# A change to a kernel

A Trainium2 kernel in raw Bass. Each change is traced through the code before it is run; then its result is given, and at the end why.

## The inputs

From the reference program:

~~~python
kernel_name = 'mk_prb_d1_jaxref_r4_607e33'
_drawn_inputs = setup_inputs
def setup_inputs(seed: int=0):
    np.random.seed(seed)
    _w = jnp.asarray
    def _L0_attn_setup():
        import jax, jax.numpy as jnp
        import numpy as np
        EMBED_DIM = 256
        NUM_HEADS = 16
        HEAD_DIM = EMBED_DIM // NUM_HEADS
        SCALING = HEAD_DIM ** (-0.5)
        key = jax.random.key(seed)
        k1, k2, k3, k4, k5 = jax.random.split(key, 5)
        B, S, E, H = (2, 512, EMBED_DIM, NUM_HEADS)
        x = jax.random.normal(k1, (B, S, E), dtype=jnp.float32)
        W_A = jax.random.normal(k2, (H, E), dtype=jnp.float32) * E ** (-0.5)
        W_V = jax.random.normal(k3, (E, E), dtype=jnp.float32) * E ** (-0.5)
        W_O = jax.random.normal(k4, (E, E), dtype=jnp.float32) * E ** (-0.5)
        b_O = jax.random.normal(k5, (E,), dtype=jnp.float32) * 0.01
        return {'x': x, 'W_A': W_A, 'W_V': W_V, 'W_O': W_O, 'b_O': b_O}
    _L0_attn_in = _L0_attn_setup()
    def _L0_ffn_setup():
        import jax, jax.numpy as jnp
        import numpy as np
        B, S, D, E, K = (4, 512, 256, 8, 2)
        H = 4 * D
        key = jax.random.key(seed)
        k0, k1, k2, k3 = jax.random.split(key, 4)
        x = jax.random.normal(k0, (B, S, D), dtype=jnp.float32)
        router_w = jax.random.normal(k1, (E, D), dtype=jnp.float32) * 0.02
        w1 = jax.random.normal(k2, (E, H, D), dtype=jnp.float32) * 0.02
        w2 = jax.random.normal(k3, (E, D, H), dtype=jnp.float32) * 0.02
        return {'x': x, 'router_w': router_w, 'w1': w1, 'w2': w2}
    _L0_ffn_in = _L0_ffn_setup()
    _d = {'L0_attn_x': _L0_attn_in['x'], 'L0_attn_W_A': _L0_attn_in['W_A'], 'L0_attn_W_V': _L0_attn_in['W_V'], 'L0_attn_W_O': _L0_attn_in['W_O'], 'L0_attn_b_O': _L0_attn_in['b_O'], 'L0_ffn_router_w': _L0_ffn_in['router_w'], 'L0_ffn_w1': _L0_ffn_in['w1'], 'L0_ffn_w2': _L0_ffn_in['w2']}
    _x0 = _d['L0_attn_x']
    _d['L0_attn_x'] = jax.random.normal(jax.random.fold_in(jax.random.key(seed), 1), (4, 1024, 256), dtype=_x0.dtype)
    del _x0
    return _d
def setup_inputs(seed=0):
    import zlib
    import numpy as np
    out = dict(_drawn_inputs(seed))
    spreads = {}
    factors = {'L0_attn_W_A': 2.862, 'L0_attn_b_O': 5.825}
    for name, (base, spread) in spreads.items():
        noise = np.random.default_rng([zlib.crc32(name.encode()), seed]).standard_normal(out[name].shape)
        drawn = base * np.exp(spread * noise) if base else spread * noise
        out[name] = jnp.asarray(drawn.astype(out[name].dtype))
    for name, factor in factors.items():
        out[name] = (out[name] * factor).astype(out[name].dtype)
    return out
~~~

## The kernel

This version passes the check below. Parts that the changes do not touch are left out, as marked.

~~~python
from contextlib import ExitStack
import concourse.bass as bass
from concourse import mybir
F32 = mybir.dt.float32
F16 = mybir.dt.float16
BF16 = mybir.dt.bfloat16
I32 = mybir.dt.int32
U32 = mybir.dt.uint32
ALU = mybir.AluOpType
ACT = mybir.ActivationFunctionType
AX = mybir.AxisListType
P = 128
B, S, D = 4, 1024, 256
NH, HD = 16, 16
NE, H = 8, 1024
TOK = B * S
NT = TOK // P
NJ = S // P
KD = D // P
KH = H // P
NP = 32
TS = 256
NTILE = (2 * TOK) // TS + NE - 1
NCOL = NTILE * TS // P
ROW = D + NE
PADROWS = 2 * P
NZ = S + P
HG = NH // NJ
NU = B * NJ
SH = 6
MAYBE = NU + NJ - SH
PC = 2
PIECE = 1024
NPIECE = NE * 4
PRE = 4
KB = 16
NBLK = 2 * NT // KB
NPAIR = NT // 2
BIG = 1e30
SCALE = float(HD) ** -0.5
EPS = 1e-5
C_ID, C_S, C_PAD, C_KEY, C_E = 0, P, P + NTILE, P + NTILE + NCOL, P + NTILE + NCOL + NE
C_F = C_E + NE
C_UT, C_ONE, C_NI = 0, P, 2 * P
C_B = 3 * P
C_TOK, C_IA, C_IR = 0, 2 * NT, 2 * NT + NCOL * KB
C_H = C_IR + P * KB
def build(nc, x, wlz, wvT, woT, b_o, w1T, w2T, const_f, const_b, const_h, zeros, out):
    x_g = x.rearrange("(b t p) d -> t p b d", p=P, t=NJ)
    x_cp = x.rearrange("(b a r) d -> b a (r d)", a=P, b=B)
    out_b = out[0:TOK, :].rearrange("(b a r) d -> b a (r d)", a=P, b=B)
    out_pair = out[0:TOK, :].rearrange("(g t p) d -> g p t d", p=P, t=2)
    w1_v = w1T.rearrange("e (k p) h -> e k p h", p=P)
    w2_v = w2T.rearrange("e (f c p) d -> e f p c d", p=P, f=2)
    with ExitStack() as ctx:
        xn_dram = nc.dram_tensor("xn_table", [TOK + PADROWS, ROW], F32).ap()
        z_dram = nc.dram_tensor("z_reversed", [B, NJ, HG, 2, NZ], BF16).ap()
        v_dram = nc.dram_tensor("v_halves", [P, 2 * NH * NJ * HD], BF16).ap()
        xn_g = xn_dram[0:TOK, :].rearrange("(b t p) d -> t p b d", p=P, t=NJ)
        xn_w8 = xn_dram[0:TOK, :].rearrange("(b t p) d -> p t b d", p=P, t=NJ)
        cursor = [16512]
        def sb(name, shape, dt, zone=None):
            size = 4 if dt in (F32, I32, U32) else 2
            for n in shape[1:]:
                size *= n
            c = cursor if zone is None else zone
            t = nc.alloc_sbuf_tensor_at(name, shape, dt, offset=c[0])
            c[0] += (size + 31) // 32 * 32
            return t
        w1_at = cursor[0]
        w1s = sb("w1s", [P, NE, 2, KD, H], BF16)
        w2_at = cursor[0]
        w2s = sb("w2s", [P, NE, KH, 2 * D], BF16)
        EXP = 2 * KD * H * 2
        xnT = sb("xnT", [P, NPAIR, 2 * D], F32, [w1_at + 4 * EXP])
        vtmp = sb("v_split3", [P, 2, NH, NJ, HD], BF16, [w1_at + 3 * EXP])
        ch = sb("const_h", [P, C_H], F16, [w1_at + 2 * EXP])
        xw = sb("x_normed", [P, NT, D], F32, [w2_at + 3 * EXP])
        zone = [w2_at + 3 * EXP]
        ohr = sb("onehot_r", [P, 2, P, KB], F16, zone)
        oha = sb("onehot_a", [P, 2, NCOL, KB], F16, zone)
        ohv = sb("onehot_v", [P, 2, NCOL, KB], F16, zone)
        ge = sb("tile_ge", [P, 2, NTILE, NE], F32, zone)
        idf = sb("list_f", [P, 2, NCOL], F32, zone)
        stage = [sb(f"w_stage{i}", [P, PIECE], F32, [w2_at + at * EXP + half * EXP // 2])
# ... lines 86 to 88 left out
        zone = [cursor[0]]
        vs = sb("v_split", [P, 3, 2, NH, NJ, HD], BF16)
        av = sb("attn_conv", [P, 3, 2, NH * HD, NJ // 2], F32, zone)
        assert zone[0] == cursor[0]
        zone = [cursor[0]]
        at = sb("attn_rows", [P, 4, D], F32, zone)
        y = sb("y", [P, 2, D], F32, zone)
        bo = sb("b_o", [P, D], F32, zone)
        xs = sb("x_sorted", [P, 2, 2, ROW], F32, zone)
        wo = sb("w_o", [P, KD, D], F32, zone)
        xT = sb("xT_split", [P, 2, KD, TS], BF16, zone)
        act = sb("gelu", [P, 2, 2 * TS], F32, zone)
        gh = sb("gelu_hi", [P, KH, TS], BF16, zone)
        gl_at = zone[0]
        gl = sb("gelu_lo", [P, KH, TS], BF16, zone)
        main_end = zone[0]
        zone = [cursor[0]]
# ... lines 106 to 109 left out
        t8 = sb("route_t8", [P, NT, NE], F32, zone)
# ... lines 111 to 123 left out
        zone = [gl_at]
# ... lines 125 to 145 left out
        tei = sb("tile_place", [P, NTILE + 1], I32)
        idt = sb("list", [P, NCOL], U32)
        g8 = sb("gate8", [P, 2, NE], F32)
        gate = sb("gate", [P, 2], F32)
        assert cursor[0] <= nc.sbuf_usable_end, (cursor[0], nc.sbuf_usable_end)
        bank = [ctx.enter_context(nc.psum_tensor(f"bank{i}", [P, 512], F32)) for i in range(4)]
        psz = ctx.enter_context(nc.psum_tensor("bank45", [P, 2, 512], F32))
        bank6 = ctx.enter_context(nc.psum_tensor("bank6", [P, 512], F32))
        bank7 = ctx.enter_context(nc.psum_tensor("bank7", [P, 512], F32))
        ps_t = (bank[0], bank[1], bank6, bank7)
        ps_lg = (bank[2], bank[3])
        ps_v = ps_t
        ps_cnt = bank[2][:, 0:2 * NE]
        ps_list = bank[2][:, P:P + NCOL]
        ps_h = [bank[0], bank[1], bank[2], bank[0]]
        ps_c = bank[3][:, 0:HG * P].rearrange("p (i c) -> p i c", c=HG * HD)
        ps_y = [psz[:, 0, 0:D], psz[:, 1, 0:D]]
        ps_x = bank6
        ps_ot, ps_o = bank7[:, 0:D], bank7[:, D:2 * D]
        ident = cf[:, C_ID:C_ID + P]
        def sems(text):
            return [ctx.enter_context(nc.semaphore(n)) for n in text.split()]
        cf_in, cb_in, ch_in, wcat_in, wv_in, wo_in, pads_out, x_out, xn_out, z_out, w8_out = sems(
            "cf_in cb_in ch_in wcat_in wv_in wo_in pads_out x_out xn_out z_out w8_out")
# ... lines 170 to 172 left out
        g_in = sems("g_in0 g_in1")
        v3_moved, acc_out = sems("v3_moved acc_out")
        consts_done, zpad_done, stats_done, aggr_done, std_done, rstd_done, coef_done, xn_done = sems(
            "consts_done zpad_done stats_done aggr_done std_done rstd_done coef_done xn_done")
# ... lines 177 to 179 left out
        ztp_done, zmax_done, zneg_done, zexp_done, zrec_done, zhi_done, zsplit_done = sems(
            "ztp_done zmax_done zneg_done zexp_done zrec_done zhi_done zsplit_done")
        route, rsub_done, route_exp, mask_done, gates_done, cnt_done, order_done = sems(
            "route rsub_done route_exp mask_done gates_done cnt_done order_done")
        cols_done, ohv_done, rows_done, listmm_done, list_done, tiles_done = sems(
            "cols_done ohv_done rows_done listmm_done list_done tiles_done")
        xtp_done, xhi_done, xlo_done, g1_done, gelu_done, glo_done, g2_done, y_done = sems(
            "xtp_done xhi_done xlo_done g1_done gelu_done glo_done g2_done y_done")
        g8_done, gate_done, conv_done, aoevac_done, aotp_done, aoT_done, wo_done, at_done = sems(
            "g8_done gate_done conv_done aoevac_done aotp_done aoT_done wo_done at_done")
        def evac_wait(eng, i):
            if i % 4 == 3:
                eng.wait_ge(evac_dve, i // 4 + 1)
            else:
                eng.wait_ge(evac_act, i - i // 4 + 1)
        def w_piece(place, q):
            if q < 2:
                return w1s[:, place, 0, q], w1s[:, place, 1, q], lambda s: s[:, :]
            half = w2s[:, place, (q - 2) * KH // 2:(q - 1) * KH // 2]
            return half[:, :, 0:D], half[:, :, D:2 * D], lambda s: s[:, :].rearrange("p (c d) -> p c d", d=D)
        def v_place(b):
            return vtmp if b == B - 1 else vs[:, b % (B - 1)]
        def acc_before(n):
            return 2 * n + min(max(n - 2, 0), NU) // 2
        def conv_at(n):
            if n < 4:
                return [PC + 2 * n, PC + 2 * n + 1]
            return [n + SH] if n + SH < NU else []
        def proj_at(n):
            if n < 4:
                return [0, 1] if n == 3 else []
            return [n - 2] if n - 2 < NU else []
        def for_tiles(eng, run):
            def units(n):
                run(n, [divmod(u, NJ) for u in conv_at(n)], [divmod(u, NJ) for u in proj_at(n)])
            for n in range(MAYBE):
                units(n)
            eng.wait_ge(tiles_done, 1)
            used = eng.value_load(tei[0:1, NTILE:NTILE + 1], min_val=2 * TOK // TS, max_val=NTILE)
            for n in range(MAYBE, NTILE):
                with eng.If(used > n):
                    units(n)
        block = ctx.enter_context(nc.Block())
        @block.sync
        def _(sp):
            def x_load(g):
                sp.dma_start(xw[:, B * g:B * (g + 1), :], x_g[g]).then_inc(x_in[g], 16)
            x_load(0)
            sp.dma_start(cf[:, :], const_f).then_inc(cf_in, 16)
            x_load(1)
            sp.dma_start(wcat[:, :, :], wlz.rearrange("(k p) n -> p k n", p=P)).then_inc(wcat_in, 16)
            for g in range(2, NJ):
                x_load(g)
            sp.dma_start(wv[:, :, :], wvT.rearrange("(k p) n -> p k n", p=P)).then_inc(wv_in, 16)
            sp.dma_start(cb[:, :], const_b).then_inc(cb_in, 16)
            sp.dma_start(ch[:, :], const_h).then_inc(ch_in, 16)
            for g in range(NJ):
                sp.wait_ge(xn_done, B * (g + 1))
                sp.dma_start(xn_g[g, :, :, 0:D], xw[:, B * g:B * (g + 1), :]).then_inc(xn_out, 16)
            sp.dma_start(xn_dram[TOK:TOK + PADROWS, :], zeros).then_inc(pads_out, 16)
            sp.dma_start(out[TOK:TOK + PADROWS, :], zeros[:, 0:D]).then_inc(pads_out, 16)
            sp.wait_ge(gates_done, 1)
            for j in range(NJ):
                sp.dma_start(xn_w8[:, j, :, D:ROW], t8[:, B * j:B * (j + 1), :]).then_inc(w8_out, 16)
            def load_piece(c):
                e = sp.value_load(e8i[0:1, 2, c // 4:c // 4 + 1], min_val=0, max_val=NE - 1)
                if c > PRE:
                    sp.wait_ge(wlo_done, c)
                _hi, _lo, view = w_piece(c // 4, c % 4)
                src = w1_v[e, c % 4] if c % 4 < 2 else w2_v[e, c % 4 - 2]
                sp.dma_start(view(stage[min(c, PRE)]), src).then_inc(stage_in[min(c, PRE)], 16)
            def toeplitz(u):
                src = z_dram[u // NJ, u % NJ]
                src = bass.AP(src.tensor, src.offset, [[1, P], [NZ, HG * 2], [1, S]])
                sp.dma_start(tz[:, u % 2].rearrange("p h l s -> p (h l) s"), src).then_inc(T_in[u % 2], 16)
            sp.wait_ge(order_done, 1)
            for c in range(PRE):
                load_piece(c)
            sp.wait_ge(zsplit_done, 1)
            for b in range(B):
                sp.dma_start(z_dram[b].rearrange("u h l s -> (u h) l s"), zhl[NP * b:NP * b + NH, :, :]
                             ).then_inc(z_out, 16)
            sp.wait_ge(z_out, 16 * B)
            for u in range(2):
                toeplitz(u)
            load_piece(PRE)
            sp.wait_ge(list_done, 1)
            sp.dma_start(wo[:, :, :], woT.rearrange("(k p) n -> p k n", p=P)).then_inc(wo_in, 16)
            sp.dma_start(bo[:, :], b_o.partition_broadcast(P)).then_inc(wo_in, 16)
            sp.wait_ge(vlo_done, NPAIR)
            sp.dma_start(v_dram[:, :], vtmp[:, :, :, :, :].rearrange("p l h j d -> p (l h j d)")
                         ).then_inc(v3_moved, 16)
            def reload(u):
                if u + 2 < NU:
                    sp.wait_ge(conv_done, u + 1)
                    toeplitz(u + 2)
            for u in range(PC):
                reload(u)
            for n in range(MAYBE):
                if 0 < n and n + PRE < NPIECE:
                    load_piece(n + PRE)
                for u in conv_at(n):
                    reload(u)
                if n == NJ + 1:
                    sp.wait_ge(aotp_done, NJ)
                    sp.wait_ge(v3_moved, 16)
                    sp.dma_start(vs[:, 0].rearrange("p l h j d -> p (l h j d)"),
                                 v_dram[:, :]).then_inc(v3_moved, 16)
        @block.gpsimd
        def _(pool):
            nc.gpsimd.memset(zhl[:, :, S:NZ], 0.0).then_inc(zpad_done, 1)
            for q in range(B):
                pool.wait_ge(x_in[2 * q + 1], 16)
                nc.gpsimd.dma_start(out_b[q], x_cp[q]).then_inc(x_out, 16)
            def gather(n):
                for m in range(2):
                    nc.gpsimd.indirect_dma_start(
                        out=xs[:, n % 2, m, :], out_offset=None, in_=xn_dram[:, :],
                        in_offset=bass.IndirectOffsetOnAxis(ap=idt[:, 2 * n + m:2 * n + m + 1], axis=0),
                    ).then_inc(g_in[n % 2], 16)
            def tile(n, convs, projs):
                ahead = acc_before(n)
                if n + 2 < NTILE:
                    pool.wait_ge(gate_done, n + 1)
                    pool.wait_ge(xtp_done, n + 1)
                    gather(n + 2)
                if projs and projs[-1][1] % 2 == 1:
                    add_rows(*projs[-1], ahead)
                    ahead = ahead + 1
                for m in range(2):
                    pool.wait_ge(y_done, 2 * n + m + 1)
                    if n == 0:
                        pool.wait_ge(x_out, 16 * B)
                    if m == 0 and n > 0:
                        pool.wait_ge(acc_out, 16 * ahead)
                    nc.gpsimd.indirect_dma_start(
                        out=out[:, :], out_offset=bass.IndirectOffsetOnAxis(
                            ap=idt[:, 2 * n + m:2 * n + m + 1], axis=0),
                        in_=y[:, m, :], in_offset=None, compute_op=ALU.add,
                    ).then_inc(acc_out, 16)
                if n >= MAYBE - 1:
                    pool.wait_ge(acc_out, 16 * acc_before(n + 1))
            def add_rows(b, j, ahead):
                pool.wait_ge(at_done, NJ * b + j + 1)
                pool.wait_ge(acc_out, 16 * ahead)
                k = (j - 1) % 4
                nc.gpsimd.dma_start(out_pair[(NJ // 2) * b + j // 2], at[:, k:k + 2, :],
                                    accum_op=ALU.add).then_inc(acc_out, 16)
            pool.wait_ge(xn_out, 16 * NJ)
            pool.wait_ge(w8_out, 16 * NJ)
            pool.wait_ge(pads_out, 32)
            pool.wait_ge(z_out, 16 * B)
            pool.wait_ge(list_done, 1)
            gather(0)
            gather(1)
            for_tiles(pool, tile)
        @block.scalar
        def _(a):
            def std_of(g):
                a.wait_ge(aggr_done, B * (g + 1))
                nc.scalar.activation(std[:, B * g:B * (g + 1)], mv[:, B * g:B * (g + 1), 1], ACT.Sqrt,
                                     bias=eps[:, :]).then_inc(std_done, 1)
            def norm(t):
                if t % B == 0:
                    a.wait_ge(coef_done, t // B + 1)
                nc.scalar.activation(xw[:, t, :], xw[:, t, :], ACT.Identity, bias=nmr[:, t:t + 1],
                                     scale=rstd[:, t:t + 1]).then_inc(xn_done, 1)
            def turned_in(i):
                if i % 4 == 3:
                    return
                a.wait_ge(tp_done, i + 1)
                nc.scalar.activation(xnT[:, i, :], ps_t[i % 4][:, :], ACT.Copy).then_inc(evac_act, 1)
            def v_hi(i):
                a.wait_ge(vmm_done, i + 1)
                b, j = i // 4, 2 * (i % 4)
                nc.scalar.activation(v_place(b)[:, 0, :, j:j + 2, :].rearrange("p h j d -> p j h d"),
                                     ps_v[i % 4].rearrange("p (j h d) -> p j h d", j=2, h=NH),
                                     ACT.Copy).then_inc(vhi_done, 1)
            def v_lo(i):
                a.wait_ge(vneg_done, i + 1)
                b, j = i // 4, 2 * (i % 4)
                nc.scalar.activation(v_place(b)[:, 1, :, j:j + 2, :].rearrange("p h j d -> p j h d"),
                                     ps_v[i % 4].rearrange("p (j h d) -> p j h d", j=2, h=NH),
                                     ACT.Copy).then_inc(vlo_done, 1)
            def split_hi(n, place, q):
                hi, _lo, view = w_piece(place, q)
                if n < 0:
                    a.wait_ge(stage_in[n + PRE], 16)
                    s = stage[n + PRE]
                else:
                    a.wait_ge(stage_in[PRE], 16 * (n + 1))
                    s = stage[PRE]
                nc.scalar.activation(hi, view(s), ACT.Copy).then_inc(whi_done, 1)
            def evacuate(u, b, j):
                a.wait_ge(conv_done, u + 1)
                dst = av[:, b % (B - 1), :, HG * HD * j:HG * HD * (j + 1), :].rearrange("p f c i -> p f i c")
                nc.scalar.activation(dst, ps_c.rearrange("p (f i) c -> p f i c", f=2),
                                     ACT.Copy).then_inc(aoevac_done, 1)
            a.wait_ge(consts_done, 1)
            nc.scalar.activation(warm[:, :], eps[:, :], ACT.Sqrt)
            std_of(0)
            for g in range(NJ):
                for t in range(B * g, B * (g + 1)):
                    norm(t)
                if g + 1 < NJ:
                    std_of(g + 1)
                if g >= 1:
                    turned_in(2 * g - 2)
                    turned_in(2 * g - 1)
                if g == 6:
                    a.wait_ge(lg_done, NT // 2)
                    nc.scalar.activation(lgz[:, 0:NT // 2, :].rearrange("p t n -> p (t n)"), ps_lg[0][:, :],
                                         ACT.Copy).then_inc(lgA_done, 1)
            turned_in(NPAIR - 2)
            turned_in(NPAIR - 1)
            for i in range(NPAIR):
# ... lines 396 to 410 left out
                                         scale=zst[:, 3:4]).then_inc(zhi_done, 1)
                if i >= NPAIR - PRE:
                    c = i - (NPAIR - PRE)
                    split_hi(c - PRE, 0, c)
            v_lo(NPAIR - 1)
            nc.scalar.activation(warm[:, :], eps[:, :], ACT.Gelu)
            def x_hi(n):
                a.wait_ge(xtp_done, n + 1)
                nc.scalar.activation(xT[:, 0].rearrange("p k n -> p (k n)"), ps_x[:, :],
                                     ACT.Copy).then_inc(xhi_done, 1)
            def turned(b, j):
                a.wait_ge(aotp_done, NJ * b + j + 1)
                nc.scalar.activation(aoT[:, :, ::-1], ps_ot.rearrange("p (k n) -> p k n", k=KD),
                                     ACT.Copy).then_inc(aoT_done, 1)
            def tile(n, convs, projs):
                for q in range(4):
                    a.wait_ge(g1_done, 4 * n + q + 1)
                    if n > 0 or q >= 2:
                        a.wait_ge(glo_done, 4 * n + q - 1)
                    nc.scalar.activation(act[:, q % 2, :], ps_h[q][:, :], ACT.Gelu)
                    nc.scalar.activation(gh[:, 2 * q:2 * q + 2, :].rearrange("p c n -> p (c n)"), ps_h[q][:, :],
                                         ACT.Gelu).then_inc(gelu_done, 1)
                if len(convs) == 2:
                    evacuate(NJ * convs[0][0] + convs[0][1], *convs[0])
                if n + 1 < NTILE:
                    x_hi(n + 1)
                if projs:
                    turned(*projs[0])
                if convs:
                    evacuate(NJ * convs[-1][0] + convs[-1][1], *convs[-1])
                if len(projs) == 2:
                    turned(*projs[1])
                if n + PRE < NPIECE:
                    split_hi(n, *divmod(n + PRE, 4))
            x_hi(0)
            for u in range(PC):
                evacuate(u, 0, u)
            a.wait_ge(xn_out, 16 * NJ)
            for_tiles(a, tile)
        @block.tensor
        def _(pe):
            def turn(i):
                pe.wait_ge(xn_done, 2 * i + 2)
                if i >= 4:
                    evac_wait(pe, i - 4)
                for t in range(2):
                    for k in range(KD):
                        ins = nc.tensor.transpose(ps_t[i % 4][:, (2 * t + k) * P:(2 * t + k + 1) * P],
                                                  xw[:, 2 * i + t, k * P:(k + 1) * P], ident)
                ins.then_inc(tp_done, 1)
            def logits(i):
                evac_wait(pe, i)
                for t in (2 * i, 2 * i + 1):
                    to = ps_lg[t // (NT // 2)][:, t % (NT // 2) * NP:(t % (NT // 2) + 1) * NP]
                    for k in range(KD):
                        ins = nc.tensor.matmul(to, xnT[:, i, (2 * (t % 2) + k) * P:(2 * (t % 2) + k + 1) * P],
                                               wcat[:, k, :], start=(k == 0), stop=(k == KD - 1),
                                               skip_group_check=True)
                    ins.then_inc(lg_done, 1)
# ... lines 470 to 481 left out
            def minus_hi(i):
                b, j = i // 4, 2 * (i % 4)
                pe.wait_ge(vhi_done, i + 1)
                nc.tensor.matmul(ps_v[i % 4].rearrange("p (j h d) -> p j h d", j=2, h=NH), cb[:, C_NI:C_NI + P],
                                 v_place(b)[:, 0, :, j:j + 2, :].rearrange("p h j d -> p j h d"),
                                 start=False, stop=True, skip_group_check=True).then_inc(vneg_done, 1)
            def z_turn():
                pe.wait_ge(lgA_done, 1)
                pe.wait_ge(lgB_done, 1)
                for j in range(NJ):
                    ins = nc.tensor.transpose(psz[:, j // 4, (j % 4) * P:(j % 4 + 1) * P],
                                              lgz[:, B * j:B * (j + 1), :].rearrange("p b n -> p (b n)"), ident)
                ins.then_inc(ztp_done, 1)
            def counts():
                pe.wait_ge(mask_done, 1)
                nc.tensor.matmul(ps_cnt[:, 0:NE], cb[:, C_ONE:C_ONE + P], prefix[:, :, NT - 1],
                                 start=True, stop=True, skip_group_check=True)
                nc.tensor.matmul(ps_cnt[:, NE:2 * NE], cb[:, C_UT:C_UT + P], prefix[:, :, NT - 1],
                                 start=True, stop=True, skip_group_check=True).then_inc(cnt_done, 1)
            def list_block(u):
                pe.wait_ge(rows_done, u + 1)
                pe.wait_ge(ohv_done, u + 1)
                for k in range(KB):
                    ins = nc.tensor.matmul(ps_list, ohr[:, u % 2, :, k], ohv[:, u % 2, :, k],
                                           start=(u == 0 and k == 0), stop=(u == NBLK - 1 and k == KB - 1),
                                           skip_group_check=True)
                ins.then_inc(listmm_done, 1)
# ... lines 509 to 532 left out
            def convolve(u, b, j):
                pe.wait_ge(T_in[j % 2], 16 * (NJ // 2 * b + j // 2) + 16)
                if b == B - 1 and j == 0:
                    pe.wait_ge(v3_moved, 32)
                if u > 0:
                    pe.wait_ge(aoevac_done, u)
                for h in range(HG):
                    for k in range(NJ):
                        for tl, vl in ((0, 0), (0, 1), (1, 0)):
                            v = vs[:, b % (B - 1), vl, HG * j + h, 0:NJ - k, :]
                            ins = nc.tensor.matmul(ps_c[:, k:NJ, h * HD:(h + 1) * HD],
                                                   tz[:, j % 2, h, tl, (NJ - 1 - k) * P:(NJ - k) * P],
                                                   v,
                                                   start=(k == 0 and tl + vl == 0),
                                                   stop=(k == NJ - 1 and tl == 1), skip_group_check=True)
                ins.then_inc(conv_done, 1)
            def x_turn(n):
                pe.wait_ge(g_in[n % 2], 32 * (n // 2) + 32)
                if n > 0:
                    pe.wait_ge(xlo_done, n)
                for k in range(KD):
                    for m in range(2):
                        ins = nc.tensor.transpose(ps_x[:, k * TS + m * P:k * TS + (m + 1) * P],
                                                  xs[:, n % 2, m, k * P:(k + 1) * P], ident)
                ins.then_inc(xtp_done, 1)
            def turn_out(b, j):
                if j == 0:
                    pe.wait_ge(aoevac_done, NJ * b + NJ)
                if b + j > 0:
                    pe.wait_ge(at_done, NJ * b + j)
                for c in range(KD):
                    ins = nc.tensor.transpose(ps_ot[:, c * P:(c + 1) * P],
                                              av[:, b % (B - 1), j // 4, c * P:(c + 1) * P, j % 4], ident)
                ins.then_inc(aotp_done, 1)
            def project_out(b, j):
                pe.wait_ge(aoT_done, NJ * b + j + 1)
                for c in range(KD):
                    ins = nc.tensor.matmul(ps_o, aoT[:, c, :], wo[:, c, :], start=(c == 0), stop=(c == KD - 1))
                ins.then_inc(wo_done, 1)
            def tile(n, convs, projs):
                e = pe.value_load(tei[0:1, n:n + 1], min_val=0, max_val=NE - 1)
                pe.wait_ge(xlo_done, n + 1)
                split = 4 * (n // 4)
                if n < NPIECE:
                    pe.wait_ge(wlo_done, split + 2)
                for q in range(4):
                    if q == 3:
                        pe.wait_ge(gelu_done, 4 * n + 1)
                    elif n > 0:
                        pe.wait_ge(gelu_done, 4 * n if q == 0 else 4 * n + q - 3)
                    for c in (2 * q, 2 * q + 1):
                        o = ps_h[q][:, (c % 2) * TS:(c % 2 + 1) * TS]
                        for k in range(KD):
                            for wl, xl in ((0, 0), (0, 1), (1, 0)):
                                ins = nc.tensor.matmul(o, w1s[:, e, wl, k, c * P:(c + 1) * P], xT[:, xl, k, :],
                                                       start=(k == 0 and wl + xl == 0),
                                                       stop=(k == KD - 1 and wl == 1))
                    ins.then_inc(g1_done, 1)
                if len(convs) == 2:
                    convolve(NJ * convs[0][0] + convs[0][1], *convs[0])
                if n + 1 < NTILE:
                    x_turn(n + 1)
                if n == 3:
                    pe.wait_ge(wo_in, 32)
                if projs:
                    turn_out(*projs[0])
                if convs:
                    convolve(NJ * convs[-1][0] + convs[-1][1], *convs[-1])
                if projs and convs:
                    project_out(*projs[0])
                if len(projs) == 2:
                    turn_out(*projs[1])
                if n < NPIECE:
                    pe.wait_ge(wlo_done, split + 4)
                for m in range(2):
                    if n > 0:
                        pe.wait_ge(y_done, 2 * n + m - 1)
                    for c in range(KH):
                        if m == 0 and c % 2 == 0:
                            pe.wait_ge(glo_done, 4 * n + c // 2 + 1)
                        hi, lo = gh[:, c, m * P:(m + 1) * P], gl[:, c, m * P:(m + 1) * P]
                        nc.tensor.matmul(ps_y[m], hi, w2s[:, e, c, D:2 * D], start=(c == 0), stop=False)
                        nc.tensor.matmul(ps_y[m], hi, w2s[:, e, c, 0:D], start=False, stop=False)
                        ins = nc.tensor.matmul(ps_y[m], lo, w2s[:, e, c, 0:D], start=False, stop=(c == KH - 1))
                    ins.then_inc(g2_done, 1)
                    if m == 0 and projs and (len(projs) == 2 or not convs):
                        project_out(*projs[-1])
            convolve(0, 0, 0)
            pe.wait_ge(vlo_done, NPAIR)
            x_turn(0)
            convolve(1, 0, 1)
            pe.wait_ge(tiles_done, 1)
            for_tiles(pe, tile)
        @block.vector
        def _(v):
            nc.vector.memset(eps[:, :], EPS).then_inc(consts_done, 1)
# ... lines 629 to 632 left out
            def stats(t):
                if t % B == 0:
                    v.wait_ge(x_in[t // B], 16)
                nc.vector.bn_stats(st[:, t % NJ, :], xw[:, t, :]).then_inc(stats_done, 1)
            def aggr(t):
                v.wait_ge(stats_done, t + 1)
                nc.vector.bn_aggr(mv[:, t, :], st[:, t % NJ, :]).then_inc(aggr_done, 1)
            def coefs(g):
                lo, hi = B * g, B * (g + 1)
                v.wait_ge(std_done, g + 1)
                nc.vector.reciprocal(rstd[:, lo:hi], std[:, lo:hi]).then_inc(rstd_done, 1)
                v.wait_ge(rstd_done, g + 1)
                nc.vector.scalar_tensor_tensor(nmr[:, lo:hi], mv[:, lo:hi, 0], -1.0, rstd[:, lo:hi],
                                               ALU.mult, ALU.mult).then_inc(coef_done, 1)
            def turned_in(i):
                v.wait_ge(tp_done, i + 1)
                nc.vector.tensor_copy(xnT[:, i, :], ps_t[i % 4][:, :]).then_inc(evac_dve, 1)
            for t in range(NT):
                stats(t)
                if t >= 1:
                    aggr(t - 1)
                if t % B == 1 and t > B:
                    coefs(t // B - 1)
                if t % NJ == NJ - 1 and t > NJ:
                    turned_in(4 * (t // NJ) - 1)
            aggr(NT - 1)
            coefs(NJ - 1)
            turned_in(NPAIR - 1)
            v.wait_ge(lg_done, NT)
            nc.vector.tensor_copy(lgz[:, NT // 2:NT, :].rearrange("p t n -> p (t n)"), ps_lg[1][:, :]
                                  ).then_inc(lgB_done, 1)
            done = [0]
            def step(ins):
                done[0] += 1
                ins.then_inc(route, 1)
                v.wait_ge(route, done[0])
            def wide(col):
                return col.unsqueeze(2).to_broadcast([P, NT, NE])
# ... lines 671 to 675 left out
            def flat(z):
                return z[:, :, :].rearrange("p a b -> p (a b)")
# ... lines 678 to 773 left out
            step(nc.vector.tensor_reduce(tef[:, NTILE:NTILE + 1], e[0], AX.X, ALU.add))
            nc.vector.tensor_copy(tei[:, :], tef[:, :]).then_inc(tiles_done, 1)
            def split_lo(n, place, q):
                hi, lo, view = w_piece(place, q)
                v.wait_ge(whi_done, n + PRE + 1)
                s = stage[n + PRE] if n < 0 else stage[PRE]
                nc.vector.tensor_tensor(lo, view(s), hi, ALU.subtract).then_inc(wlo_done, 1)
            def x_lo(n):
                v.wait_ge(xhi_done, n + 1)
                nc.vector.tensor_tensor(xT[:, 1].rearrange("p k n -> p (k n)"), ps_x[:, :],
                                        xT[:, 0].rearrange("p k n -> p (k n)"), ALU.subtract).then_inc(xlo_done, 1)
            def gates(n):
                v.wait_ge(g_in[n % 2], 32 * (n // 2) + 32)
                nc.vector.tensor_tensor(g8[:, :, :], xs[:, n % 2, :, D:ROW],
                                        teoh[:, n:n + 1, :].to_broadcast([P, 2, NE]),
                                        ALU.mult).then_inc(g8_done, 1)
                v.wait_ge(g8_done, n + 1)
                nc.vector.tensor_reduce(gate[:, :], g8[:, :, :], AX.X, ALU.add).then_inc(gate_done, 1)
            def rows(b, j):
                v.wait_ge(wo_done, NJ * b + j + 1)
                nc.vector.tensor_tensor(at[:, j % 4, :], ps_o, bo[:, :], ALU.add).then_inc(at_done, 1)
            def tile(n, convs, projs):
                for q in range(4):
                    v.wait_ge(gelu_done, 4 * n + q + 1)
                    nc.vector.tensor_tensor(gl[:, 2 * q:2 * q + 2, :].rearrange("p c n -> p (c n)"),
                                            act[:, q % 2, :],
                                            gh[:, 2 * q:2 * q + 2, :].rearrange("p c n -> p (c n)"),
                                            ALU.subtract).then_inc(glo_done, 1)
                more = n + 1 < NTILE
                if more:
                    x_lo(n + 1)
                if n == 3:
                    v.wait_ge(wo_in, 32)
                if projs and convs:
                    rows(*projs[0])
                if n + PRE < NPIECE:
                    split_lo(n, *divmod(n + PRE, 4))
                for m in range(2):
                    v.wait_ge(g2_done, 2 * n + m + 1)
                    if n > 0:
                        v.wait_ge(acc_out, 16 * acc_before(n))
                    nc.vector.tensor_scalar(y[:, m, :], ps_y[m], gate[:, m:m + 1], None,
                                            ALU.mult).then_inc(y_done, 1)
                    if m == 0 and projs and (len(projs) == 2 or not convs):
                        rows(*projs[-1])
                if more:
                    gates(n + 1)
            for q in range(PRE):
                split_lo(q - PRE, 0, q)
            x_lo(0)
            gates(0)
            for_tiles(v, tile)
def kernel(**inputs):
    import numpy as np
    import ml_dtypes
    import concourse.bacc as bacc
    from concourse import mybir as mb
    from concourse.bass_utils import run_bass_kernel_spmd as run
    cf = np.zeros((P, C_F), np.float32)
    cf[:, C_ID:C_ID + P] = np.eye(P)
    cf[:, C_S:C_S + NTILE] = np.arange(NTILE)
    cf[:, C_PAD:C_PAD + NCOL] = TOK // 2 + (np.arange(NCOL) % 2)[None, :] * P + np.arange(P)[:, None]
    cf[:, C_KEY:C_KEY + NE] = NE - 1 - np.arange(NE)
    cf[:, C_E:C_E + NE] = np.arange(NE)
    cb = np.zeros((P, C_B), np.float32)
    cb[:, C_UT:C_UT + P] = np.triu(np.ones((P, P)), 1)
    cb[:, C_ONE:C_ONE + P] = 1
    cb[:, C_NI:C_NI + P] = -np.eye(P)
    cb = cb.astype(ml_dtypes.bfloat16)
    tok = np.arange(NT) % B * S + np.arange(NT) // B * P
    tok = tok[None, :] + np.arange(P)[:, None] - TOK // 2
    ch = np.zeros((P, C_H), np.float16)
    ch[:, C_TOK:C_TOK + 2 * NT] = np.repeat(tok + (tok >= 0), 2, axis=1)
    ch[:, C_IA:C_IA + NCOL * KB] = np.repeat(np.arange(NCOL), KB)
    ch[:, C_IR:C_IR + P * KB] = np.repeat(np.arange(P) + 1, KB)
    def laid(a, *order):
        a = np.asarray(a)
        return np.ascontiguousarray(a.transpose(order) if order else a)
    wlz = np.zeros((D, NP), np.float32)
    wlz[:, 0:NH] = laid(inputs["L0_attn_W_A"], 1, 0)
    wlz[:, NH:NH + NE] = laid(inputs["L0_ffn_router_w"], 1, 0)
    arrays = {
        "x": laid(inputs["L0_attn_x"]).reshape(TOK, D),
        "wlz": wlz,
        "wvT": laid(inputs["L0_attn_W_V"], 1, 0),
        "woT": laid(inputs["L0_attn_W_O"], 1, 0),
        "b_o": laid(inputs["L0_attn_b_O"]),
        "w1T": laid(inputs["L0_ffn_w1"], 0, 2, 1),
        "w2T": laid(inputs["L0_ffn_w2"], 0, 2, 1),
        "const_f": cf,
        "const_b": cb,
        "const_h": ch,
        "zeros": np.zeros((PADROWS, ROW), np.float32),
    }
    nc = bacc.Bacc("TRN2", target_bir_lowering=False, num_devices=1)
    args = [nc.dram_tensor(n, a.shape, mb.dt.from_np(a.dtype), kind="ExternalInput").ap() for n, a in arrays.items()]
    args.append(nc.dram_tensor("out", (TOK + PADROWS, D), F32, kind="ExternalOutput").ap())
    build(nc, *args)
    r = run(nc, [arrays], core_ids=[0])
    return r.results[0]["out"][0:TOK].reshape(B, S, D)
~~~

## The check

Each version is built for the chip and then run in the instruction-level simulator with its race detector on. The run must end, and the outputs must be finite and agree with the reference within bounds. A version can fail by a data race, a semaphore race, a deadlock, NaN or inf, wrong values, a read of memory that it has not written, or a refusal by the build. The simulator fills memory that was never written with NaN and refuses most reads of bytes that still belong to an earlier tile.

## Change 1, to the kernel above

~~~diff
--- before.py
+++ after.py
@@ -76,6 +76,8 @@
         vtmp = sb("v_split3", [P, 2, NH, NJ, HD], BF16, [w1_at + 3 * EXP])
         ch = sb("const_h", [P, C_H], F16, [w1_at + 2 * EXP])
         xw = sb("x_normed", [P, NT, D], F32, [w2_at + 3 * EXP])
+        xh = [sb(f"x_halves{i}", [P, NT // 2, 2, D], BF16, [at]) for i, at in enumerate((w1_at, w2_at))]
+        xh_f = [sb(f"x_halves_words{i}", [P, NT // 2, D], F32, [at]) for i, at in enumerate((w1_at, w2_at))]
         zone = [w2_at + 3 * EXP]
         ohr = sb("onehot_r", [P, 2, P, KB], F16, zone)
         oha = sb("onehot_a", [P, 2, NCOL, KB], F16, zone)
@@ -94,6 +96,7 @@
         at = sb("attn_rows", [P, 4, D], F32, zone)
         y = sb("y", [P, 2, D], F32, zone)
         bo = sb("b_o", [P, D], F32, zone)
+        xs_h = sb("x_sorted_halves", [P, 2, 2, 2 * ROW], BF16, [zone[0]])
         xs = sb("x_sorted", [P, 2, 2, ROW], F32, zone)
         wo = sb("w_o", [P, KD, D], F32, zone)
         xT = sb("xT_split", [P, 2, KD, TS], BF16, zone)
@@ -160,7 +163,6 @@
         ps_h = [bank[0], bank[1], bank[2], bank[0]]
         ps_c = bank[3][:, 0:HG * P].rearrange("p (i c) -> p i c", c=HG * HD)
         ps_y = [psz[:, 0, 0:D], psz[:, 1, 0:D]]
-        ps_x = bank6
         ps_ot, ps_o = bank7[:, 0:D], bank7[:, D:2 * D]
         ident = cf[:, C_ID:C_ID + P]
         def sems(text):
@@ -183,8 +185,8 @@
             "route rsub_done route_exp mask_done gates_done cnt_done order_done")
         cols_done, ohv_done, rows_done, listmm_done, list_done, tiles_done = sems(
             "cols_done ohv_done rows_done listmm_done list_done tiles_done")
-        xtp_done, xhi_done, xlo_done, g1_done, gelu_done, glo_done, g2_done, y_done = sems(
-            "xtp_done xhi_done xlo_done g1_done gelu_done glo_done g2_done y_done")
+        xT_in, hl_hi, hl_done, g1_done, gelu_done, glo_done, g2_done, y_done = sems(
+            "xT_in hl_hi hl_done g1_done gelu_done glo_done g2_done y_done")
         g8_done, gate_done, conv_done, aoevac_done, aotp_done, aoT_done, wo_done, at_done = sems(
             "g8_done gate_done conv_done aoevac_done aotp_done aoT_done wo_done at_done")
         def evac_wait(eng, i):
@@ -234,8 +236,9 @@
             sp.dma_start(cb[:, :], const_b).then_inc(cb_in, 16)
             sp.dma_start(ch[:, :], const_h).then_inc(ch_in, 16)
             for g in range(NJ):
-                sp.wait_ge(xn_done, B * (g + 1))
-                sp.dma_start(xn_g[g, :, :, 0:D], xw[:, B * g:B * (g + 1), :]).then_inc(xn_out, 16)
+                sp.wait_ge(hl_done, g + 1)
+                k = B * (g % (NJ // 2))
+                sp.dma_start(xn_g[g, :, :, 0:D], xh_f[2 * g // NJ][:, k:k + B, :]).then_inc(xn_out, 16)
             sp.dma_start(xn_dram[TOK:TOK + PADROWS, :], zeros).then_inc(pads_out, 16)
             sp.dma_start(out[TOK:TOK + PADROWS, :], zeros[:, 0:D]).then_inc(pads_out, 16)
             sp.wait_ge(gates_done, 1)
@@ -252,6 +255,13 @@
                 src = z_dram[u // NJ, u % NJ]
                 src = bass.AP(src.tensor, src.offset, [[1, P], [NZ, HG * 2], [1, S]])
                 sp.dma_start(tz[:, u % 2].rearrange("p h l s -> p (h l) s"), src).then_inc(T_in[u % 2], 16)
+            def x_turn(n):
+                sp.wait_ge(g_in[n % 2], 32 * (n // 2) + 32)
+                if n > 0:
+                    sp.wait_ge(g1_done, 4 * n)
+                for m in range(2):
+                    sp.dma_start(xT[:, :, :, m * P:(m + 1) * P].rearrange("p l k n -> p (l k) n"),
+                                 xs_h[:, n % 2, m, 0:2 * D], transpose=True).then_inc(xT_in, 16)
             sp.wait_ge(order_done, 1)
             for c in range(PRE):
                 load_piece(c)
@@ -264,6 +274,7 @@
                 toeplitz(u)
             load_piece(PRE)
             sp.wait_ge(list_done, 1)
+            x_turn(0)
             sp.dma_start(wo[:, :, :], woT.rearrange("(k p) n -> p k n", p=P)).then_inc(wo_in, 16)
             sp.dma_start(bo[:, :], b_o.partition_broadcast(P)).then_inc(wo_in, 16)
             sp.wait_ge(vlo_done, NPAIR)
@@ -278,6 +289,7 @@
             for n in range(MAYBE):
                 if 0 < n and n + PRE < NPIECE:
                     load_piece(n + PRE)
+                x_turn(n + 1)
                 for u in conv_at(n):
                     reload(u)
                 if n == NJ + 1:
@@ -285,6 +297,11 @@
                     sp.wait_ge(v3_moved, 16)
                     sp.dma_start(vs[:, 0].rearrange("p l h j d -> p (l h j d)"),
                                  v_dram[:, :]).then_inc(v3_moved, 16)
+            sp.wait_ge(tiles_done, 1)
+            used = sp.value_load(tei[0:1, NTILE:NTILE + 1], min_val=2 * TOK // TS, max_val=NTILE)
+            for n in range(MAYBE, NTILE - 1):
+                with sp.If(used > n):
+                    x_turn(n + 1)
         @block.gpsimd
         def _(pool):
             nc.gpsimd.memset(zhl[:, :, S:NZ], 0.0).then_inc(zpad_done, 1)
@@ -301,7 +318,7 @@
                 ahead = acc_before(n)
                 if n + 2 < NTILE:
                     pool.wait_ge(gate_done, n + 1)
-                    pool.wait_ge(xtp_done, n + 1)
+                    pool.wait_ge(xT_in, 32 * (n + 1))
                     gather(n + 2)
                 if projs and projs[-1][1] % 2 == 1:
                     add_rows(*projs[-1], ahead)
@@ -344,6 +361,11 @@
                     a.wait_ge(coef_done, t // B + 1)
                 nc.scalar.activation(xw[:, t, :], xw[:, t, :], ACT.Identity, bias=nmr[:, t:t + 1],
                                      scale=rstd[:, t:t + 1]).then_inc(xn_done, 1)
+            def halves_hi(g):
+                k = B * (g % (NJ // 2))
+                a.wait_ge(xn_done, B * (g + 1))
+                nc.scalar.activation(xh[2 * g // NJ][:, k:k + B, 0, :], xw[:, B * g:B * (g + 1), :],
+                                     ACT.Copy).then_inc(hl_hi, 1)
             def turned_in(i):
                 if i % 4 == 3:
                     return
@@ -386,6 +408,7 @@
                 if g >= 1:
                     turned_in(2 * g - 2)
                     turned_in(2 * g - 1)
+                halves_hi(g)
                 if g == 6:
                     a.wait_ge(lg_done, NT // 2)
                     nc.scalar.activation(lgz[:, 0:NT // 2, :].rearrange("p t n -> p (t n)"), ps_lg[0][:, :],
@@ -414,10 +437,6 @@
                     split_hi(c - PRE, 0, c)
             v_lo(NPAIR - 1)
             nc.scalar.activation(warm[:, :], eps[:, :], ACT.Gelu)
-            def x_hi(n):
-                a.wait_ge(xtp_done, n + 1)
-                nc.scalar.activation(xT[:, 0].rearrange("p k n -> p (k n)"), ps_x[:, :],
-                                     ACT.Copy).then_inc(xhi_done, 1)
             def turned(b, j):
                 a.wait_ge(aotp_done, NJ * b + j + 1)
                 nc.scalar.activation(aoT[:, :, ::-1], ps_ot.rearrange("p (k n) -> p k n", k=KD),
@@ -432,8 +451,6 @@
                                          ACT.Gelu).then_inc(gelu_done, 1)
                 if len(convs) == 2:
                     evacuate(NJ * convs[0][0] + convs[0][1], *convs[0])
-                if n + 1 < NTILE:
-                    x_hi(n + 1)
                 if projs:
                     turned(*projs[0])
                 if convs:
@@ -442,7 +459,6 @@
                     turned(*projs[1])
                 if n + PRE < NPIECE:
                     split_hi(n, *divmod(n + PRE, 4))
-            x_hi(0)
             for u in range(PC):
                 evacuate(u, 0, u)
             a.wait_ge(xn_out, 16 * NJ)
@@ -546,15 +562,6 @@
                                                    start=(k == 0 and tl + vl == 0),
                                                    stop=(k == NJ - 1 and tl == 1), skip_group_check=True)
                 ins.then_inc(conv_done, 1)
-            def x_turn(n):
-                pe.wait_ge(g_in[n % 2], 32 * (n // 2) + 32)
-                if n > 0:
-                    pe.wait_ge(xlo_done, n)
-                for k in range(KD):
-                    for m in range(2):
-                        ins = nc.tensor.transpose(ps_x[:, k * TS + m * P:k * TS + (m + 1) * P],
-                                                  xs[:, n % 2, m, k * P:(k + 1) * P], ident)
-                ins.then_inc(xtp_done, 1)
             def turn_out(b, j):
                 if j == 0:
                     pe.wait_ge(aoevac_done, NJ * b + NJ)
@@ -571,7 +578,7 @@
                 ins.then_inc(wo_done, 1)
             def tile(n, convs, projs):
                 e = pe.value_load(tei[0:1, n:n + 1], min_val=0, max_val=NE - 1)
-                pe.wait_ge(xlo_done, n + 1)
+                pe.wait_ge(xT_in, 32 * (n + 1))
                 split = 4 * (n // 4)
                 if n < NPIECE:
                     pe.wait_ge(wlo_done, split + 2)
@@ -590,8 +597,6 @@
                     ins.then_inc(g1_done, 1)
                 if len(convs) == 2:
                     convolve(NJ * convs[0][0] + convs[0][1], *convs[0])
-                if n + 1 < NTILE:
-                    x_turn(n + 1)
                 if n == 3:
                     pe.wait_ge(wo_in, 32)
                 if projs:
@@ -619,7 +624,6 @@
                         project_out(*projs[-1])
             convolve(0, 0, 0)
             pe.wait_ge(vlo_done, NPAIR)
-            x_turn(0)
             convolve(1, 0, 1)
             pe.wait_ge(tiles_done, 1)
             for_tiles(pe, tile)
@@ -644,6 +648,12 @@
                 v.wait_ge(rstd_done, g + 1)
                 nc.vector.scalar_tensor_tensor(nmr[:, lo:hi], mv[:, lo:hi, 0], -1.0, rstd[:, lo:hi],
                                                ALU.mult, ALU.mult).then_inc(coef_done, 1)
+            def halves_lo(g):
+                k = B * (g % (NJ // 2))
+                half = xh[2 * g // NJ]
+                v.wait_ge(hl_hi, g + 1)
+                nc.vector.tensor_tensor(half[:, k:k + B, 1, :], xw[:, B * g:B * (g + 1), :], half[:, k:k + B, 0, :],
+                                        ALU.subtract).then_inc(hl_done, 1)
             def turned_in(i):
                 v.wait_ge(tp_done, i + 1)
                 nc.vector.tensor_copy(xnT[:, i, :], ps_t[i % 4][:, :]).then_inc(evac_dve, 1)
@@ -655,8 +665,12 @@
                     coefs(t // B - 1)
                 if t % NJ == NJ - 1 and t > NJ:
                     turned_in(4 * (t // NJ) - 1)
+                if t % B == 3 and t >= 3 * B:
+                    halves_lo(t // B - 3)
             aggr(NT - 1)
             coefs(NJ - 1)
+            for g in range(NJ - 3, NJ):
+                halves_lo(g)
             turned_in(NPAIR - 1)
             v.wait_ge(lg_done, NT)
             nc.vector.tensor_copy(lgz[:, NT // 2:NT, :].rearrange("p t n -> p (t n)"), ps_lg[1][:, :]
@@ -778,10 +792,6 @@
                 v.wait_ge(whi_done, n + PRE + 1)
                 s = stage[n + PRE] if n < 0 else stage[PRE]
                 nc.vector.tensor_tensor(lo, view(s), hi, ALU.subtract).then_inc(wlo_done, 1)
-            def x_lo(n):
-                v.wait_ge(xhi_done, n + 1)
-                nc.vector.tensor_tensor(xT[:, 1].rearrange("p k n -> p (k n)"), ps_x[:, :],
-                                        xT[:, 0].rearrange("p k n -> p (k n)"), ALU.subtract).then_inc(xlo_done, 1)
             def gates(n):
                 v.wait_ge(g_in[n % 2], 32 * (n // 2) + 32)
                 nc.vector.tensor_tensor(g8[:, :, :], xs[:, n % 2, :, D:ROW],
@@ -800,8 +810,6 @@
                                             gh[:, 2 * q:2 * q + 2, :].rearrange("p c n -> p (c n)"),
                                             ALU.subtract).then_inc(glo_done, 1)
                 more = n + 1 < NTILE
-                if more:
-                    x_lo(n + 1)
                 if n == 3:
                     v.wait_ge(wo_in, 32)
                 if projs and convs:
@@ -820,7 +828,6 @@
                     gates(n + 1)
             for q in range(PRE):
                 split_lo(q - PRE, 0, q)
-            x_lo(0)
             gates(0)
             for_tiles(v, tile)
 def kernel(**inputs):
~~~

### Trace

1. Hunks in diff order.
- SBUF: `xh[0]`/`xh_f[0]` at `w1_at`, `xh[1]`/`xh_f[1]` at `w2_at`; `xs_h` is a bf16 name for `xs`.
- `ps_x` on bank6 goes. `xtp_done`, `xhi_done` and `xlo_done` go; `xT_in`, `hl_hi` and `hl_done` come.
- SP: `xn_out` DMAs read `xh_f`. `x_turn(n)` issues two DMA transposes from `xs_h` to `xT`. It is called for 0, then n+1 in the loop, then under `If` for 35..38.
- Pool: the guard before `gather(n + 2)` becomes `xT_in`.
- Scalar: `halves_hi(g)` added, `x_hi` removed.
- PE: `x_turn` removed, `tile` waits `xT_in`.
- Vector: `halves_lo(g)` added, `x_lo` removed.

2. Are the halves laid out right? NT=32, so `xh` is [P,16,2,256] bf16, 1024 B per token tile, and `xh_f` is [P,16,256] F32, also 1024 B. For g=0, k=0 in half 0; g=3 gives k=12 with 6//8=0; g=4 gives k=0 with 8//8=1; g=7 gives k=12. The DMA source [P,4,256] matches `xn_g[g, :, :, 0:D]`. A row is 256 bf16 hi followed by 256 bf16 lo, then 8 gate words. F32 to F32 copies keep the bits. Pad rows are zero in either reading. Closed.

3. Does the transpose deliver `xT[:, l, k, n]`? The source is `xs_h[:, n % 2, m, 0:2 * D]`, [128, 512]. Column l*256+k*128+p should land at partition p, block (l k), position n. The destination view is [128, 4, 128] with block step TS, since l steps KD*TS = 2 blocks. That matches if the builder takes the 512 columns in blocks of 128. The Trainium skill's DMA page asks for HWDGE, an SBUF destination, a 2-byte dtype, partitions in a multiple of 16 and 32-byte alignment. The issuer is SP, the dtype bf16, and there are 128 partitions. The m step of `xs_h` is 1056 B = 33*32, the slot step 2112 B = 66*32, and `xT` slices start at multiples of 256 B. No rule printed refuses it. How the builder folds 512 columns is not stated, so a small doubt stays.

4. Can two transpose streams meet? All transposes come from SP, and Pool's gathers do not transpose. The silent corruption warned of needs two transposing streams. Closed.

5. `xT_in` counts. `x_turn(n)` adds 32, and PE waits 32(n+1). Can increments of tile n+1 satisfy the wait of tile n? `x_turn(n+1)` waits `g1_done` 4(n+1), and PE's g1 of tile n follows `xT_in >= 32(n+1)`. For n=0, `x_turn(1)` waits 4, which follows 32. For n=17, 72 follows 576. Pool also waits `xT_in` 32(n+1); it could see a larger value, but no partial mixing can occur below that threshold. Closed.

6. Overwrites. `xT` is rewritten by `x_turn(n)` after `g1_done` 4n, so all matmuls of tile n-1 have finished reading it. `xs[n%2]` is rewritten by `gather(n+2)` after `gate_done` n+1 and `xT_in` 32(n+1), so both readers are done. Both waiters on `g_in[n%2]` (SP and vector) have passed before the next increments. Closed.

7. Startup cycle? Scalar group g runs norm, `std_of(g+1)`, `turned_in(2g-2)`, `turned_in(2g-1)`, then `halves_hi(g)`, with `a.wait_ge(xn_done, B * (g + 1))` for its own writes. Vector runs `halves_lo(0)` at t=15, `halves_lo(4)` at t=31, then 5, 6, 7. `halves_lo(4)` needs `std_of(5)`, hence `aggr_done` 24, already reached. `turned_in(11)` precedes it at t=31, so PE's `turn(15)` is not starved. `halves_lo(7)` precedes `turned_in(15)`, and `halves_hi(7)` needs tp 13 and 14 plus `lg_done` 16, and `coef_done` 8 from `coefs(7)`, which precedes `halves_lo(7)`. No printed cycle.

8. SP in the loop. At n=0, `x_turn(1)` needs `g1_done` 4 and gather(1), then `reload(2)` waits `conv_done` 3. PE tile 0 uses toeplitz 2 and 3, issued before the loop. At n=10, PE tile 10 convolves u=16, whose toeplitz came from `reload(14)` in SP iteration 8, while `x_turn(11)` needs only g1 of tile 10 and gather(11) from pool tile 9. `load_piece(14)` waits `wlo_done` 14, from tile 9. No cycle.

9. The last trips. MAYBE=34, NTILE=39. SP n=33 issues `x_turn(34)`, with gather(34) from pool tile 32, unconditional. Under `used > n`, n=34..37 issue 35..38; gather(38) comes from pool tile 36. With used=35, pool tile 34 waits 32*35, reached by `x_turn(34)`. Closed.

10. `xh` neighbours in SBUF. EXP=8192 and each `xh` is 16384 B, i.e. 2 EXP. In w1: `ch` at 2 EXP, `vtmp` at 3, `xnT` from 4 to 8: disjoint. In w2: `xw` from 3 to 7: disjoint. But `split_hi(c - PRE, 0, c)` writes place 0 of `w1s` and `w2s`, which is where `xh` groups 0, 1 and 4, 5 lie. Is the `xn_out` read complete first? Scalar's `a.wait_ge(xn_out, 16 * NJ)` comes only before `for_tiles`. The early split waits `stage_in`, whose load follows `order_done`; SP issued the `xn_out` DMAs earlier. Another path may exist: the one-hot tensors share `xw`'s bytes, so their writer needed an `xn_out` wait, and list blocks on PE may precede the late `vmm_done` that scalar consumes. Those lines (one_hots, values and the PE order) are left out.

11. The stage buffers of the printed line sit at `w2_at + at * EXP + half * EXP // 2`, with the list of `at` left out. Place 0 is unlikely, since the splits write there while reading stages. If `at` includes 1, `load_piece(0)` overwrites `xh[1]` groups 6 or 7 after `order_done` alone. This stays open.

12. `x_turn(0)` writes `xT` before SP's `vlo_done` wait, where formerly `x_hi(0)` came after PE's. Most of the startup tensors sharing those bytes are left out. `wo` and `bo`, in the same zone, are already loaded after `list_done`, which makes reuse at that point plausible. `list_done`, `w8_out` and `z_out` stand before gather(0), hence before this transpose.

13. Numerics: hi is the bf16 rounding and lo the bf16 residue, the same split that `x_hi` and `x_lo` made. `halves_lo` has two SBUF inputs both starting at partition 0. PE removal leaves no dangling wait on a removed name in printed code.

14. Weighing. The steady loop, counts, layout and tail close. The riskiest new access is the `xn_out` read of `xh` against the first stage loads and place-0 splits; no printed `xn_out` wait orders it, and an unseen one would. If it is missing and nothing else orders the pair, a data race comes first. No printed line establishes a failure, so the forecast leans narrowly to a pass.

Verdict before the run: it passes the check (chance of passing: 54 in 100).

### Result

The version read memory that it had not written, or went out of bounds.

~~~text
RuntimeError: Attempt to read data for sbuf tensor x_halves_words0_57 (id: 14) accessed memory that's potentially conflicting with
  - x_halves0_55 (line 67, 
~~~

## Trying a fix

The message, cut after "(line 67,", says that a read through x_halves_words0 (57, id 14) met bytes conflicting with x_halves0 (55). halves_hi and halves_lo write xh[0]; SP's first xn_out DMA then reads the same bytes as xh_f[0]. The change allocated both at w1_at, but equal addresses do not make the second name's bytes its own. The same slip follows at xs and xs_h: the gather writes one, x_turn reads the other. Each write and read needs one tensor of one dtype. A bf16 table for halves and an F32 table for gates, each gathered separately, supplies this without aliases; g_in then counts 64 per tile. The x pads need only finite values, since their gates stay zero. Waits before the first load_piece also order the xh reads before reuse.

~~~diff
--- before.py
+++ after.py
@@ -54,9 +54,10 @@
     w2_v = w2T.rearrange("e (f c p) d -> e f p c d", p=P, f=2)
     with ExitStack() as ctx:
-        xn_dram = nc.dram_tensor("xn_table", [TOK + PADROWS, ROW], F32).ap()
+        xn_dram = nc.dram_tensor("xn_table", [TOK + PADROWS, 2 * D], BF16).ap()
+        w8_dram = nc.dram_tensor("w8_table", [TOK + PADROWS, NE], F32).ap()
         z_dram = nc.dram_tensor("z_reversed", [B, NJ, HG, 2, NZ], BF16).ap()
         v_dram = nc.dram_tensor("v_halves", [P, 2 * NH * NJ * HD], BF16).ap()
         xn_g = xn_dram[0:TOK, :].rearrange("(b t p) d -> t p b d", p=P, t=NJ)
-        xn_w8 = xn_dram[0:TOK, :].rearrange("(b t p) d -> p t b d", p=P, t=NJ)
+        xn_w8 = w8_dram[0:TOK, :].rearrange("(b t p) d -> p t b d", p=P, t=NJ)
         cursor = [16512]
         def sb(name, shape, dt, zone=None):
@@ -78,5 +79,4 @@
         xw = sb("x_normed", [P, NT, D], F32, [w2_at + 3 * EXP])
         xh = [sb(f"x_halves{i}", [P, NT // 2, 2, D], BF16, [at]) for i, at in enumerate((w1_at, w2_at))]
-        xh_f = [sb(f"x_halves_words{i}", [P, NT // 2, D], F32, [at]) for i, at in enumerate((w1_at, w2_at))]
         zone = [w2_at + 3 * EXP]
         ohr = sb("onehot_r", [P, 2, P, KB], F16, zone)
@@ -97,6 +97,6 @@
         y = sb("y", [P, 2, D], F32, zone)
         bo = sb("b_o", [P, D], F32, zone)
-        xs_h = sb("x_sorted_halves", [P, 2, 2, 2 * ROW], BF16, [zone[0]])
-        xs = sb("x_sorted", [P, 2, 2, ROW], F32, zone)
+        xs = sb("x_sorted", [P, 2, 2, 2 * D], BF16, zone)
+        w8s = sb("w8_sorted", [P, 2, 2, NE], F32, zone)
         wo = sb("w_o", [P, KD, D], F32, zone)
         xT = sb("xT_split", [P, 2, KD, TS], BF16, zone)
@@ -239,10 +239,13 @@
                 sp.wait_ge(hl_done, g + 1)
                 k = B * (g % (NJ // 2))
-                sp.dma_start(xn_g[g, :, :, 0:D], xh_f[2 * g // NJ][:, k:k + B, :]).then_inc(xn_out, 16)
-            sp.dma_start(xn_dram[TOK:TOK + PADROWS, :], zeros).then_inc(pads_out, 16)
+                sp.dma_start(xn_g[g], xh[2 * g // NJ][:, k:k + B, :, :].rearrange("p b l d -> p b (l d)")
+                             ).then_inc(xn_out, 16)
+            sp.dma_start(xn_dram[TOK:TOK + PADROWS, :].rearrange("(t p) d -> p t d", p=P),
+                         xh[0][:, 0:2, :, :].rearrange("p t l d -> p t (l d)")).then_inc(pads_out, 16)
+            sp.dma_start(w8_dram[TOK:TOK + PADROWS, :], zeros[:, 0:NE]).then_inc(pads_out, 16)
             sp.dma_start(out[TOK:TOK + PADROWS, :], zeros[:, 0:D]).then_inc(pads_out, 16)
             sp.wait_ge(gates_done, 1)
             for j in range(NJ):
-                sp.dma_start(xn_w8[:, j, :, D:ROW], t8[:, B * j:B * (j + 1), :]).then_inc(w8_out, 16)
+                sp.dma_start(xn_w8[:, j, :, :], t8[:, B * j:B * (j + 1), :]).then_inc(w8_out, 16)
             def load_piece(c):
                 e = sp.value_load(e8i[0:1, 2, c // 4:c // 4 + 1], min_val=0, max_val=NE - 1)
@@ -257,11 +260,13 @@
                 sp.dma_start(tz[:, u % 2].rearrange("p h l s -> p (h l) s"), src).then_inc(T_in[u % 2], 16)
             def x_turn(n):
-                sp.wait_ge(g_in[n % 2], 32 * (n // 2) + 32)
+                sp.wait_ge(g_in[n % 2], 64 * (n // 2) + 64)
                 if n > 0:
                     sp.wait_ge(g1_done, 4 * n)
                 for m in range(2):
                     sp.dma_start(xT[:, :, :, m * P:(m + 1) * P].rearrange("p l k n -> p (l k) n"),
-                                 xs_h[:, n % 2, m, 0:2 * D], transpose=True).then_inc(xT_in, 16)
+                                 xs[:, n % 2, m, :], transpose=True).then_inc(xT_in, 16)
             sp.wait_ge(order_done, 1)
+            sp.wait_ge(xn_out, 16 * NJ)
+            sp.wait_ge(pads_out, 48)
             for c in range(PRE):
                 load_piece(c)
@@ -315,4 +320,8 @@
                         in_offset=bass.IndirectOffsetOnAxis(ap=idt[:, 2 * n + m:2 * n + m + 1], axis=0),
                     ).then_inc(g_in[n % 2], 16)
+                    nc.gpsimd.indirect_dma_start(
+                        out=w8s[:, n % 2, m, :], out_offset=None, in_=w8_dram[:, :],
+                        in_offset=bass.IndirectOffsetOnAxis(ap=idt[:, 2 * n + m:2 * n + m + 1], axis=0),
+                    ).then_inc(g_in[n % 2], 16)
             def tile(n, convs, projs):
                 ahead = acc_before(n)
@@ -345,5 +354,5 @@
             pool.wait_ge(xn_out, 16 * NJ)
             pool.wait_ge(w8_out, 16 * NJ)
-            pool.wait_ge(pads_out, 32)
+            pool.wait_ge(pads_out, 48)
             pool.wait_ge(z_out, 16 * B)
             pool.wait_ge(list_done, 1)
@@ -794,6 +803,6 @@
                 nc.vector.tensor_tensor(lo, view(s), hi, ALU.subtract).then_inc(wlo_done, 1)
             def gates(n):
-                v.wait_ge(g_in[n % 2], 32 * (n // 2) + 32)
-                nc.vector.tensor_tensor(g8[:, :, :], xs[:, n % 2, :, D:ROW],
+                v.wait_ge(g_in[n % 2], 64 * (n // 2) + 64)
+                nc.vector.tensor_tensor(g8[:, :, :], w8s[:, n % 2, :, :],
                                         teoh[:, n:n + 1, :].to_broadcast([P, 2, NE]),
                                         ALU.mult).then_inc(g8_done, 1)
~~~

Every read of the halves and gates now uses the tensor that wrote them, so the refused alias and its twin in xs_h disappear. SBUF stays equal: 4096 + 128 bytes replace 4224. Four gathers make 64 per tile, and both waiters use it; pads_out totals 48. Finite pad rows times zero gates add zero. Remaining risks are the transpose's folding of 512 columns, the earlier overwrite of left-out startup tensors by x_turn(0), and an unseen waiter. Chance of passing: 57 in 100.

The patched version failed with a semaphore race.

~~~text
SemaphoreRace: The program ends on core 0 but no engine of the core is ordered after these semaphore increments. Wait for each on core 0 before the program ends (a plain Pool drain also waits for Pool's own DMAs):
  semaphore $170 xT_in: SP (I-888) (incremented it to 1104), SP (I-889) (incremented it to 1120)
~~~

### A second try, on top of the first

The first try's cause held: the alias refusal is gone, and a fault that it hid now shows. The run reached the program's end, where the increments of xT_in to 1104 and 1120 have no engine ordered after them. 1120 is 32 * 35, so they are the two transposes of x_turn(34), issued at n = 33 because SP's loop calls x_turn(n + 1). PE and Pool wait for that count only in tile 34, under used > 34, which this run did not enter. The change's unconditional x_turn(n + 1) set this off. With a larger used, the last conditional x_turn has the same gap. SP must wait for 32 * (MAYBE + 1) after its loop, and for 32 * (n + 2) within each If. Waiting on the issuer covers every value of used and leaves the early issue in place.

~~~diff
--- before.py
+++ after.py
@@ -303,4 +303,5 @@
                     sp.dma_start(vs[:, 0].rearrange("p l h j d -> p (l h j d)"),
                                  v_dram[:, :]).then_inc(v3_moved, 16)
+            sp.wait_ge(xT_in, 32 * (MAYBE + 1))
             sp.wait_ge(tiles_done, 1)
             used = sp.value_load(tei[0:1, NTILE:NTILE + 1], min_val=2 * TOK // TS, max_val=NTILE)
@@ -308,4 +309,5 @@
                 with sp.If(used > n):
                     x_turn(n + 1)
+                    sp.wait_ge(xT_in, 32 * (n + 2))
         @block.gpsimd
         def _(pool):
~~~

SP now ends only after its last two transposes have landed, whichever tile is last. No deadlock comes with the waits: x_turn(34) needs gather(34) from Pool tile 32 and g1_done 136 from PE tile 33, neither of which depends on SP's later work. Each conditional wait covers transposes issued just before it. The race report names only xT_in. What remains is the numerical comparison, above all how the transpose folds 512 columns into four blocks. Chance of passing: 85 in 100.

The patched version passed the check.

The run confirms the finished transposes and the split tables together, in the simulator only, as no chip run was made. It cures the end race. Each wait inside the `If` repeats what `g1_done` orders, except after the last transpose. This pass does not show whether the first try's waits before `load_piece` were needed. Its "one tensor of one dtype" says more than the message shows, which names two tensors and no dtype. "With a larger used, the last conditional x_turn has the same gap" fails for 39, where tile 38 waits.

## Why change 1 failed

The deciding rule for the first fault comes from the stated check: bytes belong to the tensor that wrote them, whatever the addresses and semaphores say. Before the change, the `xn_out` DMA read `xw`, the name that `norm` writes, and PE read `xs`, the name that `gather` writes.

For the halves, the separate tables satisfy the checker rather than cure a hazard: `sp.wait_ge(hl_done, g + 1)` already ordered that read, so a chip would not be harmed by it (not run).

The second rule comes from the second run: a DMA's increment must be ordered before some engine's end of the program, even when no later work uses the data. Before the change, PE's `x_turn` turned a tile ahead too, but its `xtp_done` increments were not a DMA's, and scalar's `x_hi(n + 1)` waited for them in the same trip.

The trace in hindsight. Step 2 went wrong. It counted 1024 bytes per tile under both names, said "F32 to F32 copies keep the bits" and closed, assuming that equal addresses suffice. It never asked who writes `xh_f` under that name: it appears only in its allocation and as a DMA source. Step 3 repeated the miss with `xs_h`, and step 13 looked for dangling waits, not dangling tensor names. Step 14's "No printed line establishes a failure" was therefore false, and so was its "layout and tail close". It also expected a data race first if an `xn_out` wait was missing, but the alias is refused whether or not that wait exists.

Step 9 closed too early as well. It checked that each tile finds its transposes, but not that each transpose finds a waiter. The last pair issued has none at any `used` from 32 to 38.

Steps 10 and 11 left overlaps with `xh` open. The patched version adds waits for `xn_out` and `pads_out` before the stage loads, so its pass does not show whether they were needed. Step 12's early `x_turn(0)` stayed in place and passed. The byte sums of step 2 hold, as does step 9's list of issued tiles.

To carry over. When a change adds a second `alloc_sbuf_tensor_at` name over live bytes, look for a write under the name that is read; this checker refuses most reads through a name that did not write the bytes. When work is issued one trip ahead, look for the wait that covers the last issue at each possible trip count.
